# Reordering the Vector engine's work in the second layer's step (`step1` on DVE): the degree-weighted update of x, the layer-norm moments and the low-part subtractions

A Trainium2 kernel in raw Bass, reviewed for correctness before it was run.

## The reference

~~~python
import numpy as np
import jax
import jax.numpy as jnp
def _softmax(x, axis=-1):
    return jax.nn.softmax(x, axis=axis)
def _gelu(x):
    return jax.nn.gelu(x, approximate=True)
def _silu(x):
    return jax.nn.silu(x)
def _sigmoid(x):
    return jax.nn.sigmoid(x)
def _layernorm(x, axis=-1, eps=1e-05):
    m = jnp.mean(x, axis=axis, keepdims=True)
    v = jnp.var(x, axis=axis, keepdims=True)
    return (x - m) / jnp.sqrt(v + eps)
def _scatter_add(tgt, idx, src, axis=0):
    return tgt.at[idx].add(src)
def _segment_sum(src, seg, n):
    return jax.ops.segment_sum(src, seg, n)
kernel_name = 'mk_adj_preln_d4_adj_r2_c4ac04'
def setup_inputs(seed: int=0):
    np.random.seed(seed)
    _w = jnp.asarray
    def _rec_inputs():
        import jax
        import jax.numpy as jnp
        _gk = jax.random.key(seed)
        x = -0.0002928 + 1 * jax.random.normal(jax.random.fold_in(_gk, 1), (64, 128, 256), jnp.float32)
        _w = (1.0 + jnp.arange(128, dtype=jnp.float32)) ** (-0.5)
        _w = _w / _w.mean()
        _pij = jnp.clip(0.0625 * _w[:, None] * _w[None, :], 0.0, 1.0)
        _a = jax.random.uniform(jax.random.fold_in(_gk, 2), (128, 128)) < _pij
        adj = _a.astype(jnp.int32)
        return (x, adj)
    x, adj = _rec_inputs()
    def _L0_gnn_setup():
        import jax, jax.numpy as jnp
        import numpy as np
        D_MODEL = 256
        NUM_HEADS = 8
        D_HEAD = D_MODEL // NUM_HEADS
        B, N = (4, 1024)
        key = jax.random.key(seed)
        ks = jax.random.split(key, 10)
        s = 1.0 / np.sqrt(D_MODEL)
        inp = {'h': jax.random.normal(ks[0], (B, N, D_MODEL), dtype=jnp.float32), 'adj': jax.random.randint(ks[1], (N, N), 0, 2, dtype=jnp.int32), 'Wq': jax.random.uniform(ks[2], (D_MODEL, D_MODEL), jnp.float32, -s, s), 'bq': jax.random.uniform(ks[3], (D_MODEL,), jnp.float32, -s, s), 'Wk': jax.random.uniform(ks[4], (D_MODEL, D_MODEL), jnp.float32, -s, s), 'bk': jax.random.uniform(ks[5], (D_MODEL,), jnp.float32, -s, s), 'Wv': jax.random.uniform(ks[6], (D_MODEL, D_MODEL), jnp.float32, -s, s), 'bv': jax.random.uniform(ks[7], (D_MODEL,), jnp.float32, -s, s), 'Wo': jax.random.uniform(ks[8], (D_MODEL, D_MODEL), jnp.float32, -s, s), 'bo': jax.random.uniform(ks[9], (D_MODEL,), jnp.float32, -s, s)}
        return inp
    _L0_gnn_all = _L0_gnn_setup()
    _L0_gnn_in = {k: v for k, v in _L0_gnn_all.items() if k in ('Wq', 'bq', 'Wk', 'bk', 'Wv', 'bv', 'Wo', 'bo')}
    del _L0_gnn_all
    def _L1_gnn_setup():
        import jax, jax.numpy as jnp
        import numpy as np
        B, K, DIN, DOUT = (32, 64, 256, 256)
        key = jax.random.key(seed)
        k1, k2, k3, k4 = jax.random.split(key, 4)
        x = jax.random.normal(k1, (B, K, DIN), dtype=jnp.float32)
        adj = jax.random.randint(k2, (K, K), 0, 2, dtype=jnp.int32)
        W = jax.random.normal(k3, (DOUT, 2 * DIN), dtype=jnp.float32) * 0.02
        b = jax.random.normal(k4, (DOUT,), dtype=jnp.float32) * 0.02
        return {'x': x, 'adj': adj, 'W': W, 'b': b}
    _L1_gnn_all = _L1_gnn_setup()
    _L1_gnn_in = {k: v for k, v in _L1_gnn_all.items() if k in ('W', 'b')}
    del _L1_gnn_all
    def _L2_gnn_setup():
        import jax, jax.numpy as jnp
        import numpy as np
        LEAKY_ALPHA = 0.01
        NEG_INF = -1000000000.0
        LN_EPS = 1e-05
        def _gat_heads(x, adj, W, a):
            O = W.shape[-1]
            Wh = jnp.einsum('bnf,hfo->bhno', x, W)
            f1 = jnp.einsum('bhno,ho->bhn', Wh, a[:, :O])
            f2 = jnp.einsum('bhno,ho->bhn', Wh, a[:, O:])
            e = f1[:, :, :, None] + f2[:, :, None, :]
            e = jnp.where(e > 0, e, LEAKY_ALPHA * e)
            e = jnp.where(adj[None, None] > 0, e, NEG_INF)
            attn = jax.nn.softmax(e, axis=-1)
            return jnp.einsum('bhnm,bhmo->bhno', attn, Wh)
        key = jax.random.key(seed)
        ks = jax.random.split(key, 10)
        B, N, F_in, F_hid, H, F_out, D_ff = (8, 1024, 256, 256, 4, 256, 256)
        s = 0.05
        return {'enc_inputs': jax.random.normal(ks[0], (B, N, F_in), jnp.float32), 'adj': jax.random.randint(ks[1], (N, N), 0, 2, jnp.int32), 'W_heads': jax.random.normal(ks[2], (H, F_in, F_hid), jnp.float32) * s, 'a_heads': jax.random.normal(ks[3], (H, 2 * F_hid), jnp.float32) * s, 'W_out': jax.random.normal(ks[4], (H * F_hid, F_out), jnp.float32) * s, 'a_out': jax.random.normal(ks[5], (2 * F_out,), jnp.float32) * s, 'w1': jax.random.normal(ks[6], (F_out, D_ff), jnp.float32) * s, 'b1': jnp.zeros((D_ff,), jnp.float32), 'w2': jax.random.normal(ks[7], (D_ff, F_out), jnp.float32) * s, 'b2': jnp.zeros((F_out,), jnp.float32), 'ln_gamma': jnp.ones((F_out,), jnp.float32), 'ln_beta': jnp.zeros((F_out,), jnp.float32)}
    _L2_gnn_all = _L2_gnn_setup()
    _L2_gnn_in = {k: v for k, v in _L2_gnn_all.items() if k in ('W_heads', 'a_heads', 'W_out', 'a_out', 'w1', 'b1', 'w2', 'b2', 'ln_gamma', 'ln_beta')}
    del _L2_gnn_all
    def _L3_gnn_setup():
        import jax, jax.numpy as jnp
        import numpy as np
        B, N, F, F1 = (512, 75, 256, 128)
        NEG = -1000000000.0
        ALPHA = 0.2
        key = jax.random.key(seed)
        k1, k2, k3, k4 = jax.random.split(key, 4)
        X = jax.random.normal(k1, (B, N, F), dtype=jnp.float32)
        A = jax.random.randint(k2, (N, N), 0, 2, dtype=jnp.int32)
        W = jax.random.normal(k3, (F, F1), dtype=jnp.float32) * (1.0 / np.sqrt(F))
        a = jax.random.normal(k4, (2, F1, 1), dtype=jnp.float32) * (1.0 / np.sqrt(F1))
        return {'X': X, 'A': A, 'W': W, 'a': a}
    _L3_gnn_all = _L3_gnn_setup()
    _L3_gnn_in = {k: v for k, v in _L3_gnn_all.items() if k in ('W', 'a')}
    del _L3_gnn_all
    return {'x': x, 'adj': adj, 'L0_gnn_Wq': _L0_gnn_in['Wq'], 'L0_gnn_bq': _L0_gnn_in['bq'], 'L0_gnn_Wk': _L0_gnn_in['Wk'], 'L0_gnn_bk': _L0_gnn_in['bk'], 'L0_gnn_Wv': _L0_gnn_in['Wv'], 'L0_gnn_bv': _L0_gnn_in['bv'], 'L0_gnn_Wo': _L0_gnn_in['Wo'], 'L0_gnn_bo': _L0_gnn_in['bo'], 'L1_gnn_W': _L1_gnn_in['W'], 'L1_gnn_b': _L1_gnn_in['b'], 'L2_gnn_W_heads': _L2_gnn_in['W_heads'], 'L2_gnn_a_heads': _L2_gnn_in['a_heads'], 'L2_gnn_W_out': _L2_gnn_in['W_out'], 'L2_gnn_a_out': _L2_gnn_in['a_out'], 'L2_gnn_w1': _L2_gnn_in['w1'], 'L2_gnn_b1': _L2_gnn_in['b1'], 'L2_gnn_w2': _L2_gnn_in['w2'], 'L2_gnn_b2': _L2_gnn_in['b2'], 'L2_gnn_ln_gamma': _L2_gnn_in['ln_gamma'], 'L2_gnn_ln_beta': _L2_gnn_in['ln_beta'], 'L3_gnn_W': _L3_gnn_in['W'], 'L3_gnn_a': _L3_gnn_in['a']}
def reference(x, adj, L0_gnn_Wq, L0_gnn_bq, L0_gnn_Wk, L0_gnn_bk, L0_gnn_Wv, L0_gnn_bv, L0_gnn_Wo, L0_gnn_bo, L1_gnn_W, L1_gnn_b, L2_gnn_W_heads, L2_gnn_a_heads, L2_gnn_W_out, L2_gnn_a_out, L2_gnn_w1, L2_gnn_b1, L2_gnn_w2, L2_gnn_b2, L2_gnn_ln_gamma, L2_gnn_ln_beta, L3_gnn_W, L3_gnn_a):
    import jax
    import jax.numpy as jnp
    def _L0_gnn_ref(h, adj, Wq, bq, Wk, bk, Wv, bv, Wo, bo):
        import jax, jax.numpy as jnp
        import numpy as np
        D_MODEL = 256
        NUM_HEADS = 8
        D_HEAD = D_MODEL // NUM_HEADS
        B, N = (4, 1024)
        b, n, _ = h.shape
        def split_heads(x):
            return x.reshape(b, n, NUM_HEADS, D_HEAD).transpose(0, 2, 1, 3)
        q = split_heads(h @ Wq.T + bq)
        k = split_heads(h @ Wk.T + bk)
        v = split_heads(h @ Wv.T + bv)
        scale = 1.0 / np.sqrt(D_HEAD)
        scores = jnp.einsum('bhqd,bhkd->bhqk', q, k) * scale
        mask = (adj == 0)[None, None, :, :]
        scores = jnp.where(mask, -jnp.inf, scores)
        attn = jax.nn.softmax(scores, axis=-1)
        out = jnp.einsum('bhqk,bhkd->bhqd', attn, v)
        out = out.transpose(0, 2, 1, 3).reshape(b, n, D_MODEL)
        return out @ Wo.T + bo
    def _L1_gnn_ref(x, adj, W, b):
        import jax, jax.numpy as jnp
        import numpy as np
        B, K, DIN, DOUT = (32, 64, 256, 256)
        Din = x.shape[-1]
        Wi, Wj = (W[:, :Din], W[:, Din:])
        mi = jnp.einsum('bkd,od->bko', x, Wi)
        mj = jnp.einsum('bkd,od->bko', x, Wj)
        a = adj.astype(x.dtype)
        deg = a.sum(axis=1)
        out = deg[None, :, None] * (mi + b) + jnp.einsum('ij,bjo->bio', a, mj)
        return out
    def _L2_gnn_ref(enc_inputs, adj, W_heads, a_heads, W_out, a_out, w1, b1, w2, b2, ln_gamma, ln_beta):
        import jax, jax.numpy as jnp
        import numpy as np
        LEAKY_ALPHA = 0.01
        NEG_INF = -1000000000.0
        LN_EPS = 1e-05
        def _gat_heads(x, adj, W, a):
            O = W.shape[-1]
            Wh = jnp.einsum('bnf,hfo->bhno', x, W)
            f1 = jnp.einsum('bhno,ho->bhn', Wh, a[:, :O])
            f2 = jnp.einsum('bhno,ho->bhn', Wh, a[:, O:])
            e = f1[:, :, :, None] + f2[:, :, None, :]
            e = jnp.where(e > 0, e, LEAKY_ALPHA * e)
            e = jnp.where(adj[None, None] > 0, e, NEG_INF)
            attn = jax.nn.softmax(e, axis=-1)
            return jnp.einsum('bhnm,bhmo->bhno', attn, Wh)
        B, N, _ = enc_inputs.shape
        h = jax.nn.elu(_gat_heads(enc_inputs, adj, W_heads, a_heads))
        h = jnp.transpose(h, (0, 2, 1, 3)).reshape(B, N, -1)
        out = _gat_heads(h, adj, W_out[None], a_out[None])[:, 0]
        out = jax.nn.elu(out)
        ffn = jnp.maximum(out @ w1 + b1, 0.0) @ w2 + b2
        y = ffn + out
        mu = jnp.mean(y, axis=-1, keepdims=True)
        var = jnp.var(y, axis=-1, keepdims=True)
        return (y - mu) / jnp.sqrt(var + LN_EPS) * ln_gamma + ln_beta
    def _L3_gnn_ref(X, A, W, a):
        import jax, jax.numpy as jnp
        import numpy as np
        B, N, F, F1 = (512, 75, 256, 128)
        NEG = -1000000000.0
        ALPHA = 0.2
        h = jnp.einsum('bnf,fo->bno', X, W)
        att_self = jnp.einsum('bno,od->bnd', h, a[0])
        att_neigh = jnp.einsum('bno,od->bnd', h, a[1])
        e = att_self + jnp.swapaxes(att_neigh, 1, 2)
        e = jax.nn.leaky_relu(e, ALPHA)
        adj = A.astype(h.dtype)
        e = e + NEG * (1.0 - adj)[None, :, :]
        alpha = jax.nn.softmax(e, axis=-1)
        out = jnp.einsum('bij,bjo->bio', alpha, h)
        return jnp.concatenate([out, h], axis=-1)
    h = jnp.maximum(_layernorm(x, axis=-1), 0.0)
    x = x + _L0_gnn_ref(h, adj, L0_gnn_Wq, L0_gnn_bq, L0_gnn_Wk, L0_gnn_bk, L0_gnn_Wv, L0_gnn_bv, L0_gnn_Wo, L0_gnn_bo)
    h = jnp.maximum(_layernorm(x, axis=-1), 0.0)
    x = x + _L1_gnn_ref(h, adj, L1_gnn_W, L1_gnn_b)
    h = jnp.maximum(_layernorm(x, axis=-1), 0.0)
    x = x + _L2_gnn_ref(h, adj, L2_gnn_W_heads, L2_gnn_a_heads, L2_gnn_W_out, L2_gnn_a_out, L2_gnn_w1, L2_gnn_b1, L2_gnn_w2, L2_gnn_b2, L2_gnn_ln_gamma, L2_gnn_ln_beta)
    h = jnp.maximum(_layernorm(x, axis=-1), 0.0)
    x = x + _L3_gnn_ref(h, adj, L3_gnn_W, L3_gnn_a)
    return x
_drawn_inputs = setup_inputs
def setup_inputs(seed=0):
    import zlib
    import numpy as np
    out = dict(_drawn_inputs(seed))
    spreads = {'L2_gnn_b1': (0.0, 0.278),
     'L2_gnn_b2': (0.0, 0.1),
     'L2_gnn_ln_gamma': (1.0, 0.2),
     'L2_gnn_ln_beta': (0.0, 0.1)}
    factors = {'L0_gnn_Wq': 8.0,
     'L0_gnn_bq': 8.0,
     'L0_gnn_Wk': 8.0,
     'L0_gnn_bk': 8.0,
     'L0_gnn_bv': 2.716,
     'L2_gnn_a_heads': 5.153,
     'L2_gnn_a_out': 6.536,
     'L3_gnn_a': 4.387}
    for name, (base, spread) in spreads.items():
        noise = np.random.default_rng([zlib.crc32(name.encode()), seed]).standard_normal(out[name].shape)
        drawn = base * np.exp(spread * noise) if base else spread * noise
        out[name] = jnp.asarray(drawn.astype(out[name].dtype))
    for name, factor in factors.items():
        out[name] = (out[name] * factor).astype(out[name].dtype)
    return out
~~~

## The kernel before

This version passed the check below.

Parts that the change does not touch are left out, as marked.

~~~python
import numpy as np
import concourse.bass as bass
from concourse import mybir
from contextlib import ExitStack
FP32 = mybir.dt.float32
BF16 = mybir.dt.bfloat16
F32R = mybir.dt.float32r
INT32 = mybir.dt.int32
ALU = mybir.AluOpType
ACT = mybir.ActivationFunctionType
AX = mybir.AxisListType
N = 128
D = 256
KC = D // N
G = 2
H0, DH = 8, 32
H2 = 4
F3 = 128
LN_EPS = 1e-5
LEAK2, LEAK3 = 0.01, 0.2
NEG = -1e9
HIDE = -3e38
PHASES = 4
# ... lines 24 to 41 left out
PLACES = 7
DRAINING = 3
# ... lines 44 to 48 left out
LAST_BEGUN = PLACES * DRAINING - 2
def positive(n):
    return not isinstance(n, int) or n > 0
def build_program(nc, x, adj, L0_gnn_Wq, L0_gnn_bq, L0_gnn_Wk, L0_gnn_bk, L0_gnn_Wv, L0_gnn_bv, L0_gnn_Wo,
# ... lines 53 to 55 left out
    B = x.shape[0]
    NG = B // G
    GD = G * D
# ... lines 59 to 61 left out
    with ctx:
        def sb(name, shape, dt=FP32):
            return ctx.enter_context(nc.sbuf_tensor(name, shape, dt))
        def sem(name):
            return ctx.enter_context(nc.semaphore(name))
        x_all = sb("x_all", [N, B, D])
        wh_f = sb("wh_f", [N, KC, DH])
        ffn1 = sb("ffn1", [N, KC, D])
# ... lines 70 to 88 left out
        edge = sb("edge", [N, N])
        deg = sb("deg", [N, 1])
        edges = sb("edges", [N, 1])
        poison = sb("poison", [N, 1])
# ... lines 93 to 140 left out
        def taker(stack):
            return lambda name, shape, dt=FP32: stack.enter_context(nc.sbuf_tensor(name, shape, dt))
# ... lines 143 to 178 left out
        bank = [ctx.enter_context(nc.psum_tensor(f"bank{i}", [N, 512], FP32)) for i in range(8)]
# ... lines 180 to 204 left out
        class Pre:
            def __init__(self, k):
                self.stats = sem(f"stats{k}")
                self.norm = sem(f"norm{k}")
                self.h = sem(f"h{k}")
                self.bias = sem(f"bias{k}")
                self.x = sem(f"x_done{k}")
        pre = [Pre(k) for k in range(4)]
        def early(k, g):
            return k in (1, 2) and isinstance(g, int) and g < 2
# ... lines 215 to 219 left out
        def pre_dve(dve, k, at):
            there, k, g, p = pre_group(k, at, -2)
            if not there:
                return
            s = pre[k]
            if k == 0:
                dve.wait_ge(x_loaded[p], (g - p) * 8 + 16)
            if k == 3 or early(k, g):
                dve.wait_ge(pre[k - 1].x, g + 1)
            for c in range(G):
                last = nc.vector.bn_stats(st[:, p, c, :], x_all[:, bass.ds(g * G + c, 1), :].rearrange("p a d -> p (a d)"))
            last.then_inc(s.stats, 1)
        def stats_written(dve, k, at):
            there, k, g, p = pre_group(k, at, -2)
            if there:
                dve.wait_ge(pre[k].stats, g * 2 + 1)
        def moments_dve(k, at):
            there, k, g, p = pre_group(k, at, -2)
            if not there:
                return
            s = pre[k]
            for c in range(G):
                last = nc.vector.bn_aggr(mv[:, p, c, :], st[:, p, c, :])
            last.then_inc(s.stats, 1)
        def pre_pool(pool, k, at):
            there, k, g, p = pre_group(k, at, -2)
            if not there:
                return
            s = pre[k]
            pool.wait_ge(s.stats, g * 2 + 2)
            if early(k, g):
                pool.wait_ge(pre[k - 1].h, NG + g - 1)
            elif positive(g - 1):
                pool.wait_ge(s.h, g - 1)
            nc.gpsimd.tensor_tensor(var_eps[:, p, :], mv[:, p, :, 1], eps_tile[:, :], ALU.add).then_inc(s.norm, 1)
            pool.wait_ge(s.norm, g * 4 + 1)
            nc.gpsimd.tensor_tensor(rstd[:, p, :], var_eps[:, p, :], pow_half[:, :], ALU.pow).then_inc(s.norm, 1)
            pool.wait_ge(s.norm, g * 4 + 2)
            nc.gpsimd.tensor_tensor(mean_rstd[:, p, :], mv[:, p, :, 0], rstd[:, p, :], ALU.mult).then_inc(s.norm, 1)
            pool.wait_ge(s.norm, g * 4 + 3)
            nc.gpsimd.tensor_tensor(shift[:, p, :], mean_rstd[:, p, :], minus_one[:, :], ALU.mult).then_inc(s.norm, 1)
        def pre_act(act, k, at, lag=-1):
            there, k, g, p = pre_group(k, at, lag)
            if not there:
                return
            s = pre[k]
            act.wait_ge(s.norm, g * 4 + 4)
            for c in range(G):
                last = nc.scalar.activation(h[:, p, c, :], x_all[:, bass.ds(g * G + c, 1), :].rearrange("p a d -> p (a d)"),
                                            ACT.Relu, bias=shift[:, p, c:c + 1], scale=rstd[:, p, c:c + 1])
            last.then_inc(s.h, 1)
        def x_group(g):
            return x_all[:, bass.ds(g * G, G), :]
        def bias_pool(pool, k, at, row):
            there, g, p = at.group(0)
            if not there:
                return
            pool.wait_ge(pre[k].h, g + 1)
            nc.gpsimd.tensor_tensor(x_group(g), x_group(g), row[:, :, :].broadcast_to([N, G, D]), ALU.add).then_inc(pre[k].bias, 1)
        hT0_hi = sem("hT0_hi")
        hT0_lo = sem("hT0_lo")
# ... lines 281 to 305 left out
        mj_low = sem("mj_low")
        mi_added = sem("mi_added")
        o1_full = sem("o1_full")
        hT2_full = sem("hT2_full")
# ... lines 310 to 366 left out
        LATER_LOADS = []
# ... lines 368 to 383 left out
        ROWS_LOADED, LATER_LOADED = 16 * 5, 16 * len(LATER_LOADS)
        MASKS_DONE, BV_DONE, BO_DONE = 2, 3, 6
        LATE_FIRST = 4
        LATE_DONE = 4 + 8 * H2 + 4 + 1
        @block.sync
        def _(sp):
# ... lines 390 to 400 left out
            with sp.Fori(2, NG // 2) as i:
                for p in range(2):
                    sp.wait_ge(x_loaded[p], i * 16)
                    sp.dma_start(x_group(i * 2 + p), x_d[:, bass.ds((i * 2 + p) * G, G), :]).then_inc(x_loaded[p], 16)
            with sp.Fori(0, NG) as g:
                sp.wait_ge(pre[PHASES - 1].x, g + 1)
                sp.dma_start(out_d[:, bass.ds(g * G, G), :], x_group(g)).then_inc(out_stored, 16)
            sp.wait_ge(out_stored, NG * 16)
        @block.gpsimd
        def _(pool):
# ... lines 411 to 430 left out
            if PHASES > 2:
                def step2(at):
# ... lines 433 to 435 left out
                    if there:
                        pool.wait_ge(y_step, g * 3 + 3)
                        nc.gpsimd.tensor_tensor(var_y[:, :], mv_y[:, :, 1], eps_tile[:, :], ALU.add).then_inc(y_norm, 1)
                        pool.wait_ge(y_norm, g * 2 + 1)
                        nc.gpsimd.tensor_tensor(rstd_y[:, :], var_y[:, :], pow_half[:, :], ALU.pow).then_inc(y_norm, 1)
# ... lines 441 to 449 left out
        def _(dve):
# ... lines 451 to 469 left out
            def masks():
# ... lines 471 to 473 left out
                for i in range(4):
                    nc.vector.tensor_scalar(hide0[:, i, :], adj_f[:, :], 0.0, HIDE, ALU.is_equal, ALU.mult)
                link(nc.vector.tensor_scalar(edge[:, :], adj_f[:, :], 0.0, 0.0, ALU.not_equal, ALU.add, accum_out=edges[:, :]))
                assert count[0] == MASKS_DONE
            def value_bias():
# ... lines 479 to 481 left out
                for c in range(KC):
                    last = nc.vector.tensor_scalar(bv_wide[:, c, :], ones[:, :], bv_c[:, c:c + 1], None, ALU.mult)
                link(last)
                assert count[0] == BV_DONE
                link(nc.vector.reciprocal(poison[:, :], edges[:, :]))
                link(nc.vector.tensor_scalar(poison[:, :], poison[:, :], 0.0, None, ALU.mult))
            def output_bias():
                dve.wait_ge(weights_T, 5)
                link(nc.vector.tensor_tensor(bo_row[:, 0, :], bank[2][:, 0:D], bo_row[:, 0, :], ALU.add))
                assert count[0] == BO_DONE
            prod4 = prod[:, 0:KC * D].rearrange("p (c o) -> p c o", c=KC)
# ... lines 493 to 499 left out
            def late_masks():
                dve.wait_ge(later_loads_done, LATER_LOADED)
                for k in range(4):
                    nc.vector.tensor_scalar(hide2[:, k, :], adj_f[:, :], 0.0, HIDE, ALU.is_le, ALU.mult)
                late(nc.vector.reduce_sum(deg[:, :], adj_f[:, :], AX.X))
                late(nc.vector.tensor_scalar(degb_row[:, 0, :], degb_row[:, 0, :], deg[:, :], None, ALU.mult))
                late(nc.vector.tensor_scalar(neg3[:, :], adj_f[:, :], -1.0, 1.0, ALU.mult, ALU.add))
                late(nc.vector.tensor_scalar(neg3[:, :], neg3[:, :], NEG, None, ALU.mult))
            def late_product(t):
                j = t - LATE_FIRST
                if 0 <= j < 2 * H2:
                    late(nc.vector.tensor_tensor(prod4, wh[:, :, j % H2, :], av[:, j % H2, j // H2:j // H2 + 1, :].broadcast_to([N, KC, D]), ALU.mult))
                if 2 * H2 <= j < 4 * H2:
                    k = slice(j % H2 * KC, (j % H2 + 1) * KC)
                    late(nc.vector.tensor_tensor(prod4, wout[:, k, 0:D], a_out_rows[:, j // H2 - 2:j // H2 - 1, :].broadcast_to([N, KC, D]), ALU.mult))
                if 4 * H2 <= j < 4 * H2 + 2:
                    s = j - 4 * H2
                    late(nc.vector.tensor_tensor(prod3, w3[:, :, 0:F3], a3_rows[:, s:s + 1, :].broadcast_to([N, KC, F3]), ALU.mult))
            def late_sum(t):
                j = t - LATE_FIRST
# ... lines 520 to 533 left out
            def step0(at):
                f, g, p = at.group(0)
                b, gb, pb = at.group(1)
                def probs_T(r):
                    dve.wait_ge(pT0_full, gb * 4 + r + 1)
# ... lines 539 to 541 left out
                if f:
                    if not positive(g):
                        value_bias()
                    dve.wait_ge(k_full, g + 1)
                    if positive(g):
                        dve.wait_ge(s0_full, g * 4)
                    for c in range(KC):
                        last = nc.vector.tensor_scalar(kT[:, c], bank[0][:, c * 256:(c + 1) * 256].rearrange("p (c n) -> p c n", c=G),
                                                       bk_c[:, c:c + 1], None, ALU.add)
                    last.then_inc(k_ready, 1)
                if b:
                    probs_T(1)
                pre_dve(dve, 0, at)
                stats_written(dve, 0, at)
                if isinstance(at.t, int) and at.t == -1:
                    key_weights()
                if isinstance(at.t, int):
                    late_product(at.t)
                if b:
                    dve.wait_ge(p0_ready, gb * 4 + 4)
                    if positive(gb):
                        dve.wait_ge(rT_full, gb)
                    nc.vector.reciprocal(rsum0[:, :, :], sum0[:, pb]).then_inc(rsum0_step, 1)
                moments_dve(0, at)
                if b:
                    dve.wait_ge(rsum0_step, gb * 2 + 1)
                    nc.vector.tensor_scalar(rwide0[:, :, :].rearrange("p i (r e) -> p (i r) e", e=DH),
                                            rsum0[:, :, :].rearrange("p i r -> p (i r)").unsqueeze(2).broadcast_to([N, 4 * 4, DH]),
                                            poison[:, :], None, ALU.add).then_inc(rsum0_step, 1)
                    probs_T(3)
                n, gn, _ = at.group(-1)
                if n:
                    dve.wait_ge(hT0_hi, gn + 1)
                    nc.vector.tensor_tensor(hT_lo[:, :, :, :], bank[0][:, :].rearrange("p (k c n) -> p k c n", k=KC, c=G),
                                            hT_hi[:, :, :, :].bitcast(FP32), ALU.subtract).then_inc(hT0_lo, 1)
                if isinstance(at.t, int) and at.t == 3:
                    late_masks()
                if isinstance(at.t, int):
                    late_sum(at.t)
                if isinstance(at.t, int) and at.t == -1:
                    other_weights()
                    masks()
                if isinstance(at.t, int) and at.t == 0:
                    output_bias()
                if b:
                    dve.wait_ge(av_full, gb + 1)
                    dve.wait_ge(rT_ready, gb + 1)
                    if positive(gb):
                        dve.wait_ge(o_full, gb)
                    nc.vector.tensor_tensor(att0T[:, :, :, :], bank[2][:, :].rearrange("p (k c n) -> p k c n", k=KC, c=G),
                                            rsumT[:, :, :, :], ALU.mult).then_inc(aT_ready, 1)
                def top(r):
                    dve.wait_ge(s0_full, g * 4 + r + 1)
                    nc.vector.tensor_reduce(negtop0[:, r, :], bank[4 + r][:, :].rearrange("p (k n) -> p k n", k=4), AX.X,
                                            ALU.max, negate=True).then_inc(top0_step, 1)
                    dve.wait_ge(top0_step, g * 8 + 2 * r + 1)
                    nc.vector.tensor_scalar(negtop0[:, r, :], negtop0[:, r, :], float(DH) ** -0.5, None, ALU.mult).then_inc(top0_step, 1)
                if f:
                    if positive(g):
                        dve.wait_ge(p0_ready, g * 4)
                    for r in range(4):
                        top(r)
                if b and isinstance(gb, int) and gb == NG - 1:
                    low_weights1()
                if b:
                    dve.wait_ge(o_full, gb + 1)
                    dve.wait_ge(pre[0].bias, gb + 1)
                    nc.vector.tensor_tensor(x_group(gb), bank[3][:, :].rearrange("p (c d) -> p c d", c=G), x_group(gb),
                                            ALU.add).then_inc(pre[0].x, 1)
            run_steps(dve, NG, step0, deepest=LATE_FIRST + 4 * H2 + 3)
            assert late_count[0] == LATE_DONE
            def step1(at):
                n, gn, pn = at.group(-1)
                b, gb, pb = at.group(1)
                z, gz, pz = at.group(2)
                pre_dve(dve, 1, at)
                stats_written(dve, 1, at)
                if n:
                    dve.wait_ge(hT1_high, gn + 1)
                    if positive(gn - 1):
                        dve.wait_ge(m1_full, gn - 1)
                    nc.vector.tensor_tensor(hT1_lo[:, pn], bank[pn][:, :].rearrange("p (k c n) -> p k c n", k=KC, c=G),
                                            hT1_hi[:, pn].bitcast(FP32), ALU.subtract).then_inc(hT1_low, 1)
                moments_dve(1, at)
                if b:
                    dve.wait_ge(mj_high, gb + 1)
                    if positive(gb - 1):
                        dve.wait_ge(o1_full, gb - 1)
                    for c in range(G):
                        last = nc.vector.tensor_tensor(mj_lo[:, pb, c, :], bank[4 + 2 * pb + c][:, D:2 * D], mj_hi[:, pb, c, :].bitcast(FP32),
                                                       ALU.subtract)
                    last.then_inc(mj_low, 1)
                if b:
                    dve.wait_ge(pre[1].bias, gb + 1)
                    for c in range(G):
                        xs = x_all[:, bass.ds(gb * G + c, 1), :].rearrange("p a d -> p (a d)")
                        last = nc.vector.scalar_tensor_tensor(xs, bank[4 + 2 * pb + c][:, 0:D], deg[:, :], xs, ALU.mult, ALU.add)
                    last.then_inc(mi_added, 1)
                if z:
                    dve.wait_ge(o1_full, gz + 1)
                    dve.wait_ge(mi_added, gz + 1)
                    nc.vector.tensor_tensor(x_group(gz), bank[2 + pz][:, :].rearrange("p (c d) -> p c d", c=G), x_group(gz),
                                            ALU.add).then_inc(pre[1].x, 1)
                if isinstance(at.t, int) and 1 <= at.t <= 3:
                    lo, w, hi = ((wf_lo[:, :, DH:2 * DH], wh_f[:, :, :], wf_hi[:, :, DH:2 * DH]), (flat(ffn1_lo), flat(ffn1), flat(ffn1_hi)),
                                 (flat(ffn2_lo), flat(ffn2), flat(ffn2_hi)))[at.t - 1]
                    dve.wait_ge(w_hi, at.t)
                    nc.vector.tensor_tensor(lo, w, hi.bitcast(FP32), ALU.subtract).then_inc(w_lo, 1)
            if PHASES > 1:
                run_steps(dve, NG, step1, begun=-1)
            def step2(at):
                f, g, p = at.group(0)
                m, gm, pm = at.group(1)
                o2, go, po = at.group(2)
                l, gl, pl = at.group(3)
                e, ge, pe_ = at.group(4)
                def elu_head(i):
                    dve.wait_ge(hd2_exp, gm * 4 + i + 1)
                    nc.vector.tensor_scalar(em[:, i % 2], em[:, i % 2], 1.0, -1.0, ALU.min, ALU.add).then_inc(hd2_elu, 1)
                    dve.wait_ge(hd2_elu, gm * 8 + 2 * i + 1)
                    nc.vector.tensor_tensor(em[:, i % 2], bank[3 + i % 2][:, :].rearrange("p (k n) -> p k n", k=KC), em[:, i % 2],
                                            ALU.max).then_inc(hd2_elu, 1)
                def low_head(i, gm):
                    dve.wait_ge(hd2_hi, gm * 4 + i + 1)
                    nc.vector.tensor_tensor(headsT_lo[:, i].rearrange("p k c n -> p k (c n)"), em[:, i % 2],
                                            headsT_hi[:, i].rearrange("p k c n -> p k (c n)").bitcast(FP32), ALU.subtract).then_inc(hd2_lo, 1)
                def soft(c):
                    dve.wait_ge(scores2, g * 2 + c + 1)
                    nc.vector.scalar_tensor_tensor(probs[:, c], probs[:, c], LEAK2, probs[:, c], ALU.mult, ALU.max).then_inc(soft2, 1)
                    dve.wait_ge(soft2, g * 4 + c * 2 + 1)
                    nc.vector.tensor_reduce(negtop2[:, c, :], probs[:, c], AX.X, ALU.max, negate=True).then_inc(soft2, 1)
                def normalise(c):
                    dve.wait_ge(exp2, g * 2 + c + 1)
                    nc.vector.reciprocal(rsum2[:, c, :], sum2[:, c, :]).then_inc(soft2n, 1)
                    dve.wait_ge(soft2n, g * 4 + c * 2 + 1)
                    nc.vector.tensor_tensor(probs[:, c], probs[:, c], rsum2[:, c, :].unsqueeze(2).broadcast_to([N, H2, N]),
                                            ALU.mult).then_inc(soft2n, 1)
                def wh2_out():
                    dve.wait_ge(wo2_full, go * 4 + 4)
                    if positive(go - 1):
                        dve.wait_ge(at3_full, go - 1)
                    nc.vector.tensor_copy(wh2[:, po, 1, :], bank[6][:, 0:D + 2]).then_inc(wh2_dve, 1)
                if f:
                    dve.wait_ge(hT2_high, g + 1)
                    nc.vector.tensor_tensor(hT2_lo[:, :, :, :], bank[0][:, :].rearrange("p (k c n) -> p k c n", k=KC, c=G),
                                            hT2_hi[:, :, :, :].bitcast(FP32), ALU.subtract).then_inc(hT2, 1)
                if e:
                    dve.wait_ge(y_full, ge + 1)
                    if positive(ge):
                        dve.wait_ge(pre[2].x, ge)
                    nc.vector.tensor_tensor(y[:, :], bank[7][:, :].rearrange("p (c d) -> p c d", c=G),
                                            b2_row[:, :, :].broadcast_to([N, G, D]), ALU.add).then_inc(y_step, 1)
                if o2:
                    low_head(3, go)
                last_stage_step(at, 0, step3)
                if f:
                    dve.wait_ge(f_full, g + 1)
                    if positive(g):
                        dve.wait_ge(s2_full, g * 2)
                    nc.vector.tensor_copy(f_high[:, :], bank[0][0:64, 0:N]).then_inc(lr_step, 1)
                    dve.wait_ge(lr_step, g * 4 + 1)
                    nc.vector.scalar_tensor_tensor(f_part[:, :], f_high[:, :].bitcast(FP32), low_rows[0:64], bank[0][0:64, 0:N],
                                                   ALU.mult, ALU.add).then_inc(lr_step, 1)
                    dve.wait_ge(lr_step, g * 4 + 2)
                    nc.vector.tensor_scalar(left[:, :], f_part[:, :], left_mul[0:64], left_add[0:64], ALU.mult, ALU.add)
                    nc.vector.tensor_scalar(right_rows[:, :], f_part[:, :], right_mul[0:64], right_add[0:64],
                                            ALU.mult, ALU.add).then_inc(lr_step, 1)
                    dve.wait_ge(lr_step, g * 4 + 3)
                    nc.vector.tensor_tensor(right[:, :, :], right_rows[:, :].unsqueeze(1).broadcast_to([64, H2, N]),
                                            head_rows[0:64], ALU.mult).then_inc(lr_step, 1)
                    if not positive(g):
                        for half in range(2):
                            heads = slice(2 * half, 2 * half + 2)
# ... lines 715 to 717 left out
                if l:
                    dve.wait_ge(scores3, gl + 1)
                    nc.vector.scalar_tensor_tensor(t3[:, 0], t3[:, 0], LEAK2, t3[:, 0], ALU.mult, ALU.max).then_inc(top3, 1)
                    dve.wait_ge(top3, gl * 2 + 1)
                    nc.vector.tensor_reduce(negtop[:, :], t3[:, 0], AX.X, ALU.max, negate=True).then_inc(top3, 1)
# ... lines 723 to 730 left out
                if l:
# ... lines 732 to 734 left out
                    for c in range(G):
                        last = nc.vector.tensor_scalar(t3[:, 0, c, :], t3[:, 0, c, :], rsum3[:, c:c + 1], None, ALU.mult)
                    last.then_inc(p3_ready, 1)
                last_stage_step(at, 2, step3)
# ... lines 739 to 753 left out
                if m:
                    low_head(0, gm)
                moments_dve(2, at)
                if m:
                    low_head(1, gm)
                last_stage_step(at, 4, step3)
                if l:
                    dve.wait_ge(at3_exp, gl + 1)
                    nc.vector.tensor_scalar(em3[:, :, :, :], em3[:, :, :, :], 1.0, -1.0, ALU.min, ALU.add).then_inc(at3_elu, 1)
                    dve.wait_ge(at3_elu, gl * 2 + 1)
                    if positive(gl):
# ... lines 765 to 788 left out
                if e:
                    dve.wait_ge(y_step, ge * 3 + 3)
                    for c in range(G):
                        last = nc.vector.scalar_tensor_tensor(y[:, c, :], y[:, c, :], mv_y[:, c, 0:1], gamma_row[:, 0, :],
                                                              ALU.subtract, ALU.mult)
                    last.then_inc(yn_ready, 1)
                    dve.wait_ge(yn_ready, ge + 1)
                    dve.wait_ge(y_norm, ge * 2 + 2)
                    dve.wait_ge(pre[2].bias, ge + 1)
                    for c in range(G):
                        xs = x_all[:, bass.ds(ge * G + c, 1), :].rearrange("p a d -> p (a d)")
                        last = nc.vector.scalar_tensor_tensor(xs, y[:, c, :], rstd_y[:, c:c + 1], xs, ALU.mult, ALU.add)
                    last.then_inc(pre[2].x, 1)
                if o2:
                    wh2_out()
# ... lines 804 to 807 left out
            def step3(at):
# ... lines 809 to 813 left out
                if e:
                    dve.wait_ge(at4_full, ge + 1)
                    if positive(ge):
                        dve.wait_ge(pre[3].x, ge)
                    nc.vector.reciprocal(rsum4_c[:, :], sum4[:, pe_, :]).then_inc(rsum4, 1)
                if m:
                    dve.wait_ge(h3_ready, gm + 1)
                    xs = x_all[:, bass.ds(gm * G, G), F3:D]
                    nc.vector.tensor_tensor(xs, xs, h3[:, at.quarter(1), :, 0:F3], ALU.add)
                stats_written(dve, 3, at)
                if e:
                    dve.wait_ge(rsum4, ge + 1)
                    for c in range(G):
                        xs = x_all[:, bass.ds(ge * G + c, 1), 0:F3].rearrange("p a d -> p (a d)")
                        last = nc.vector.scalar_tensor_tensor(xs, bank[4][:, c * F3:(c + 1) * F3], rsum4_c[:, c:c + 1], xs, ALU.mult, ALU.add)
                    last.then_inc(pre[3].x, 1)
                moments_dve(3, at)
                if m:
                    dve.wait_ge(scores4, gm + 1)
                    nc.vector.scalar_tensor_tensor(t4[:, pm], t4[:, pm], LEAK3, t4[:, pm], ALU.mult, ALU.max).then_inc(soft4, 1)
                    dve.wait_ge(soft4, gm * 3 + 1)
                    nc.vector.tensor_tensor(t4[:, pm], t4[:, pm], neg3[:, :].unsqueeze(1).broadcast_to([N, G, N]), ALU.add).then_inc(soft4, 1)
                if m:
                    dve.wait_ge(soft4, gm * 3 + 2)
# ... lines 838 to 846 left out
        def _(act):
# ... lines 848 to 853 left out
            def step0(at):
                f, g, p = at.group(0)
                b, gb, pb = at.group(1)
                def probs_T(r):
                    act.wait_ge(pT0_full, gb * 4 + r + 1)
# ... lines 859 to 861 left out
                def exp(r, g, p):
# ... lines 863 to 865 left out
                    for i in range(4):
                        last = nc.scalar.activation(probs[:, r, i, :], bank[4 + r][:, i * N:(i + 1) * N], ACT.Exp,
                                                    bias=negtop0[:, r, i:i + 1], scale=float(DH) ** -0.5,
                                                    accum_out=sum0[:, p, i, r:r + 1])
                    last.then_inc(p0_ready, 1)
                if f:
# ... lines 872 to 876 left out
                    for c in range(KC):
                        last = nc.scalar.activation(qT[:, c], bank[1][:, c * 256:(c + 1) * 256].rearrange("p (c n) -> p c n", c=G),
                                                    ACT.Identity, bias=bq_c[:, c:c + 1])
                    last.then_inc(q_ready, 1)
                if b:
                    exp(2, gb, pb)
                    probs_T(0)
                    exp(3, gb, pb)
                n, gn, _ = at.group(-1)
                if f:
# ... lines 887 to 923 left out
            def step1(at):
                n, gn, pn = at.group(-1)
                b, gb, pb = at.group(1)
                if n:
                    act.wait_ge(hT1_full, gn + 1)
# ... lines 929 to 931 left out
                if b:
# ... lines 933 to 935 left out
                    for c in range(G):
                        last = nc.scalar.copy(mj_hi[:, pb, c, :], bank[4 + 2 * pb + c][:, D:2 * D])
                    last.then_inc(mj_high, 1)
                ahead, ga, _ = at.group(-2)
# ... lines 940 to 949 left out
            def step2(at):
# ... lines 951 to 974 left out
                def exp_scores(c):
                    act.wait_ge(soft2, g * 4 + c * 2 + 2)
                    for hh in range(H2):
                        last = nc.scalar.activation(probs[:, c, hh, :], probs[:, c, hh, :], ACT.Exp, bias=negtop2[:, c, hh:hh + 1],
                                                    accum_out=sum2[:, c, hh:hh + 1])
                    last.then_inc(exp2, 1)
# ... lines 981 to 1000 left out
                if l:
# ... lines 1002 to 1006 left out
                    for c in range(G):
                        last = nc.scalar.activation(t3[:, 0, c, :], bank[7][:, c * N:(c + 1) * N], ACT.Identity,
                                                    bias=wh2[:, pl, c, D:D + 1])
                    last.then_inc(scores3, 1)
                last_stage_step(at, 1, step3)
                if m:
                    exp_head(0)
                if l:
                    act.wait_ge(top3, gl * 2 + 2)
                    for c in range(G):
                        last = nc.scalar.activation(t3[:, 0, c, :], t3[:, 0, c, :], ACT.Exp, bias=negtop[:, c:c + 1],
                                                    accum_out=sum3[:, 0, c:c + 1])
                    last.then_inc(exp3, 1)
# ... lines 1020 to 1060 left out
                if l:
# ... lines 1062 to 1064 left out
                    for c in range(KC):
                        last = nc.scalar.activation(uT[:, c], bank[7][:, c * 256:(c + 1) * 256].rearrange("p (c n) -> p c n", c=G),
                                                    ACT.Relu, bias=b1_c[:, c:c + 1])
                    last.then_inc(u_relu, 1)
                if f:
# ... lines 1070 to 1079 left out
            def step3(at):
# ... lines 1081 to 1083 left out
                if m:
# ... lines 1085 to 1087 left out
                    for c in range(G):
                        last = nc.scalar.activation(t4[:, pm, c, :], bank[2][:, c * N:(c + 1) * N], ACT.Identity,
                                                    bias=h3[:, at.quarter(1), c, F3:F3 + 1])
                    last.then_inc(scores4, 1)
                if l:
# ... lines 1093 to 1105 left out
                if m:
# ... lines 1107 to 1109 left out
                    for c in range(G):
                        last = nc.scalar.activation(t4[:, pm, c, :], t4[:, pm, c, :], ACT.Exp, bias=negtop4[:, c:c + 1],
                                                    accum_out=sum4[:, pm, c:c + 1])
                    last.then_inc(exp4, 1)
# ... lines 1114 to 1116 left out
        def _(pe):
# ... lines 1118 to 1149 left out
            def step0(at):
                f, g, p = at.group(0)
                b, gb, pb = at.group(1)
                def project_T(dst, w_hi, w_lo):
                    for o in range(KC):
# ... lines 1155 to 1166 left out
                def probs_T(r):
# ... lines 1168 to 1170 left out
                    if positive(gb) and r == 1:
                        pe.wait_ge(pre[0].x, gb)
                    if r == 2:
                        pe.wait_ge(pT0_act, gb * 2 + 1)
# ... lines 1175 to 1204 left out
                if n:
                    pe.wait_ge(pre[0].h, gn + 1)
                    if positive(gn):
                        pe.wait_ge(k_ready, gn)
# ... lines 1209 to 1219 left out
                if b:
# ... lines 1221 to 1227 left out
                    for k in range(KC):
                        for c in range(G):
                            i = k * G + c
                            for r in range(4):
                                last = nc.tensor.matmul(bank[2][r * DH:(r + 1) * DH, i * N:(i + 1) * N], v1[:, pb, c, k * 4 + r, :],
                                                        probsT[:, r, i, :], start=True, stop=True)
                    last.then_inc(av_full, 1)
# ... lines 1235 to 1255 left out
            def step1(at):
                n, gn, pn = at.group(-1)
                f, g, p = at.group(0)
                b, gb, pb = at.group(1)
                if n:
                    pe.wait_ge(pre[1].h, gn + 1)
                    if positive(gn - 1):
                        pe.wait_ge(hT1_low, gn - 1)
                    transpose_group(bank[pn], h[:, pn]).then_inc(hT1_full, 1)
                if f:
                    pe.wait_ge(hT1_low, g + 1)
                    if positive(g - 1):
                        pe.wait_ge(mj_low, g - 1)
                        pe.wait_ge(mi_added, g - 1)
                    for c in range(G):
                        for k in range(KC):
# ... lines 1272 to 1275 left out
                if b:
                    pe.wait_ge(mj_low, gb + 1)
                    if positive(gb - 1):
                        pe.wait_ge(pre[1].x, gb - 1)
                    if isinstance(gb, int) and gb == 1:
                        pe.wait_ge(pre[0].x, NG)
                    for a, m in ((adjT_hi, mj_hi), (adjT_hi, mj_lo), (adjT_lo, mj_hi)):
                        last = nc.tensor.matmul(bank[2 + pb][:, :], a[:, :], m[:, pb].rearrange("p c d -> p (c d)"),
                                                start=(a is adjT_hi and m is mj_hi), stop=(a is adjT_lo))
                    last.then_inc(o1_full, 1)
# ... lines 1286 to 1289 left out
            def step2(at):
# ... lines 1291 to 1357 left out
                def scores():
# ... lines 1359 to 1361 left out
                    if not positive(g):
                        pe.wait_ge(pre[1].x, NG)
                    for c in range(G):
                        nc.tensor.matmul(bank[1 + c][:, :], ident_bf[:, :], hide2[:, :, :], start=True, stop=False)
# ... lines 1366 to 1397 left out
                if f:
                    pe.wait_ge(pre[2].h, g + 1)
                    if positive(g):
                        pe.wait_ge(lr_step, g * 4)
# ... lines 1402 to 1455 left out
            def step3(at):
# ... lines 1457 to 1481 left out
                if l:
                    pe.wait_ge(pT4_ready, gl + 1)
                    if positive(gl):
                        pe.wait_ge(pre[3].x, gl)
                    for c in range(G):
                        last = nc.tensor.matmul(bank[4][:, c * F3:(c + 1) * F3], p4T[:, c, :], h3[:, at.quarter(2), c, 0:F3], start=True, stop=True)
                    last.then_inc(at4_full, 1)
                if n:
                    pe.wait_ge(pre[3].h, gn + 1)
                    if positive(gn):
                        pe.wait_ge(hT3, gn)
# ... lines 1493 to 1508 left out
_INS = ['x', 'adj', 'L0_gnn_Wq', 'L0_gnn_bq', 'L0_gnn_Wk', 'L0_gnn_bk', 'L0_gnn_Wv', 'L0_gnn_bv', 'L0_gnn_Wo', 'L0_gnn_bo',
        'L1_gnn_W', 'L1_gnn_b', 'L2_gnn_W_heads', 'L2_gnn_a_heads', 'L2_gnn_W_out', 'L2_gnn_a_out', 'L2_gnn_w1', 'L2_gnn_b1',
        'L2_gnn_w2', 'L2_gnn_b2', 'L2_gnn_ln_gamma', 'L2_gnn_ln_beta', 'L3_gnn_W', 'L3_gnn_a']
def kernel(**inputs):
# ... lines 1513 to 1519 left out
    args = [nc.dram_tensor(name, a.shape, mybir.dt.from_np(a.dtype), kind="ExternalInput").ap() for name, a in arrays.items()]
    out = nc.dram_tensor("out_x", arrays["in_x"].shape, FP32, kind="ExternalOutput").ap()
# ... lines 1522 to 1524 left out
~~~

## The change

The change reorders DVE's work inside `step1`. The residual update `x += deg * mi` now runs as soon as its bias has been added, straight after the statistics, and fills the gap before the moments. `moments_dve` moves ahead of the `hT1_lo` subtraction, so GPSIMD can begin the next group's normalisation sooner. The arithmetic and the number of semaphore increments per group stay the same.

~~~diff
--- before.py
+++ after.py
@@ -615,29 +615,29 @@
                 b, gb, pb = at.group(1)
                 z, gz, pz = at.group(2)
                 pre_dve(dve, 1, at)
                 stats_written(dve, 1, at)
+                if b:
+                    dve.wait_ge(pre[1].bias, gb + 1)
+                    for c in range(G):
+                        xs = x_all[:, bass.ds(gb * G + c, 1), :].rearrange("p a d -> p (a d)")
+                        last = nc.vector.scalar_tensor_tensor(xs, bank[4 + 2 * pb + c][:, 0:D], deg[:, :], xs, ALU.mult, ALU.add)
+                    last.then_inc(mi_added, 1)
+                moments_dve(1, at)
                 if n:
                     dve.wait_ge(hT1_high, gn + 1)
                     if positive(gn - 1):
                         dve.wait_ge(m1_full, gn - 1)
                     nc.vector.tensor_tensor(hT1_lo[:, pn], bank[pn][:, :].rearrange("p (k c n) -> p k c n", k=KC, c=G),
                                             hT1_hi[:, pn].bitcast(FP32), ALU.subtract).then_inc(hT1_low, 1)
-                moments_dve(1, at)
                 if b:
                     dve.wait_ge(mj_high, gb + 1)
                     if positive(gb - 1):
                         dve.wait_ge(o1_full, gb - 1)
                     for c in range(G):
                         last = nc.vector.tensor_tensor(mj_lo[:, pb, c, :], bank[4 + 2 * pb + c][:, D:2 * D], mj_hi[:, pb, c, :].bitcast(FP32),
                                                        ALU.subtract)
                     last.then_inc(mj_low, 1)
-                if b:
-                    dve.wait_ge(pre[1].bias, gb + 1)
-                    for c in range(G):
-                        xs = x_all[:, bass.ds(gb * G + c, 1), :].rearrange("p a d -> p (a d)")
-                        last = nc.vector.scalar_tensor_tensor(xs, bank[4 + 2 * pb + c][:, 0:D], deg[:, :], xs, ALU.mult, ALU.add)
-                    last.then_inc(mi_added, 1)
                 if z:
                     dve.wait_ge(o1_full, gz + 1)
                     dve.wait_ge(mi_added, gz + 1)
                     nc.vector.tensor_tensor(x_group(gz), bank[2 + pz][:, :].rearrange("p (c d) -> p c d", c=G), x_group(gz),
~~~

## The check

The check is the build for the chip, then a run in the instruction-level simulator with its race detector on. The run must end, and the outputs must be finite and agree with the reference within bounds. The ways it can end:

A. it passes
B. a data race: two accesses to the same memory (SBUF, PSUM or DRAM) that nothing orders, a PSUM bank conflict among them
C. a semaphore race: a wait that different increments can meet, or an increment or clear that is not ordered with a wait and can change what the wait sees
D. deadlock or hang: instructions wait on each other for ever, whether the build finds the cycle, the simulator stops, or the run times out
E. NaN or inf turns up in an output or on the way
F. wrong values: finite, but they differ from the reference by more than the check allows
G. a read of memory that was never written or still holds another tile's data, or an access out of bounds
H. the build refuses the kernel: no space, an operand or instruction that the hardware rules do not allow, or a check of the builder such as low-precision accumulation
I. the chip stops the program with an error

## The review, before the run

**Notation.** At DVE trip t, the groups are n = t+1, b = t-1, z = t-2. PE in trip t transposes group t+1, writes mi and mj of group t into `bank[4 + 2*p + c]`, then computes o1 of group t-1.

**The moved update (least trusted place).** It reads `bank[4 + 2 * pb + c][:, 0:D]`, which PE writes as the mi half of group gb. The only wait in front of it is `dve.wait_ge(pre[1].bias, gb + 1)`. In the old order, `dve.wait_ge(mj_high, gb + 1)` came earlier in the same trip. ACT raises `mj_high` after copying columns D:2D of those banks, so that wait covered both PE's matmuls and ACT's read.

Does `bias` imply that the matmuls are done?
- `bias_pool` waits for `pre[k].h >= g + 1`, the normalised h of the group. That is an input of the matmuls, not their result.
- GPSIMD's other waits visible here are on `stats`, `h` and its own `norm`. They reach at most h of group t-1 by that point, which ACT made trips before its mj copy of group t-1.

Do DVE's earlier waits imply it?
- In trip t-1, `hT1_lo` waits for `m1_full >= gn - 1 = t-1`, which covers groups 0..t-2.
- Its `hT1_high >= t+1` proves PE's transpose of group t. PE issues that just before the matmuls of group t-1.
- `mj_high >= t-1` covers group t-2.
- z's `o1_full >= t-2` proves o1 of group t-3, which follows m1 of group t-2.
- None reaches m1 of group t-1. Waits that do, `m1_full >= t` (for t > 0) and `mj_high >= t` among them, all come after the read in trip t.

First trip with b: t = 1, gb = 0, banks 4 and 5. DVE has passed `hT1_high >= 2`, and the `m1_full` wait was skipped because gn-1 was 0. It then needs `pre[1].bias >= 1`, which asks only for h of group 0. PE's write of mi for group 0 into banks 4 and 5 and DVE's read have no path between them. If DVE wins, it reads old contents of those banks or an unfinished sum.

**Second conflict on the same banks.** ACT's `nc.scalar.copy(mj_hi[:, pb, c, :], bank[4 + 2 * pb + c][:, D:2 * D])` for the same group is also unordered with the DVE read. The Trainium skill's PSUM page says two engines on one bank and quadrant collide even at disjoint columns, reads against reads included. A wait on `m1_full` alone would therefore still leave ACT and DVE in one bank; `mj_high` closed both.

**Checked and found safe.**
- Bank reuse: PE waits for `mj_low >= g-1` and `mi_added >= g-1` before rewriting the parity. Both still follow the reads they stand for.
- `mj_lo` still waits for `mj_high >= gb+1`, and for `o1_full >= gb-1` before overwriting its buffer.
- `hT1_lo` keeps its `hT1_high` and `m1_full` waits.
- x: bias, then mi, then o1 is kept by `bias >= gb+1` and `mi_added >= gz+1`. The statistics read group t+2, a different slice.
- Moments: `stats_written` still precedes `moments_dve`, and `stats` still rises by two per group in the same order.
- Counts: one increment per group of `mi_added`, `hT1_low` and `mj_low`, all from DVE, as before.
- Deadlock: moments in trip t now follow `bias >= t`, raised in GPSIMD's trip t-1. That needs moments from no later than DVE's trip t-2 and an h already made, so there is no cycle.
- Shapes, dtypes and operands are unchanged, so the build has no new reason to refuse.

Wrong values could follow from stale mi, but a race detector would name the unordered PSUM access first. A pass would need an ordering wait in a part not shown, and every wait visible on DVE, ACT and GPSIMD falls one group short.

Chances: A 4%, B 88%, C 2%, D 1%, E 1%, F 2%, G 1%, H 0%, I 1%.

Forecast: B.

## The result

The version failed with a data race.

~~~text
PsumBankConflict: PSUM bank conflict (core 0): DVE READ(bank4) and the earlier PE WRITE(bank4) both use PSUM bank 4, partitions 0-31, and nothing orders them: the earlier instruction is PE instruction #3241 and engine DVE is only synchronized with PE instructions through #3235. Two engines may not access one 2048-byte PSUM bank within the same 32-partition quadrant at the same time, reads included and whether or not their bytes overlap (here partitions 0-127 on PE and 0-127 on DVE): the bank is one single-ported RAM per partition and the hardware does not arbitrate. On trn2 the NEFF runs to completion and NRT reports TRAINIUM_NC_ERROR_TYPE_PSUM_COLLISION (NRT_EXEC_COMPLETED_WITH_ERR, code 1004), a colliding read can return corrupted data and a colliding Activation or DVE write is mostly dropped; measured for every pairing of a PE write, an Activation read or write and a DVE read or write in one block, clean across quadrants and across banks. Order the two with a semaphore wait, or put them on different banks. (neuron-cc's scheduler fences such pairs, in a pass concourse does not run; Tile serializes the accesses to each PSUM bank.)
Prior Instruction I-7979 :  PE Matmult out=[dt.float32@bank4_set:[[512, 128], [1, 512]]] in=[dt.float32r@w1T_hi_set+512:[[1024, 128], [1, 512]], dt.float32r@hT1_lo_set+256:[[1024, 128], [1, 128]]] start_tensor_calc=False stop_tensor_calc=True tile_size=(128, 128) tile_position=(0, 0) 
Current Instruction I-2536 : DVE TensorScalarPtr wait:S[bias1]>=1 out=[dt.float32@x_all_set:[[16384, 128], [1, 256]]] in=[dt.float32@bank4_set:[[512, 128], [1, 256]], dt.float32@deg_set:[[1, 128], [1, 1]], dt.float32@x_all_set:[[16384, 128], [1, 256]]] op0=AluOpType.mult reverse0=False op1=AluOpType.add reverse1=False apply_transpose=False is_tensor_scalar_addr=False is_scalar_tensor_tensor=True is_tensor_tensor_scan=False negate_second_output=False 
~~~

## The repair

A later version passed the same check. Against the failing version:

~~~diff
--- before.py
+++ after.py
@@ -610,44 +610,44 @@
                                             ALU.add).then_inc(pre[0].x, 1)
             run_steps(dve, NG, step0, deepest=LATE_FIRST + 4 * H2 + 3)
             assert late_count[0] == LATE_DONE
             def step1(at):
                 n, gn, pn = at.group(-1)
                 b, gb, pb = at.group(1)
                 z, gz, pz = at.group(2)
                 pre_dve(dve, 1, at)
                 stats_written(dve, 1, at)
-                if b:
-                    dve.wait_ge(pre[1].bias, gb + 1)
-                    for c in range(G):
-                        xs = x_all[:, bass.ds(gb * G + c, 1), :].rearrange("p a d -> p (a d)")
-                        last = nc.vector.scalar_tensor_tensor(xs, bank[4 + 2 * pb + c][:, 0:D], deg[:, :], xs, ALU.mult, ALU.add)
-                    last.then_inc(mi_added, 1)
+                if z:
+                    dve.wait_ge(o1_full, gz + 1)
+                    dve.wait_ge(mi_added, gz + 1)
+                    nc.vector.tensor_tensor(x_group(gz), bank[2 + pz][:, :].rearrange("p (c d) -> p c d", c=G), x_group(gz),
+                                            ALU.add).then_inc(pre[1].x, 1)
                 moments_dve(1, at)
                 if n:
                     dve.wait_ge(hT1_high, gn + 1)
                     if positive(gn - 1):
                         dve.wait_ge(m1_full, gn - 1)
                     nc.vector.tensor_tensor(hT1_lo[:, pn], bank[pn][:, :].rearrange("p (k c n) -> p k c n", k=KC, c=G),
                                             hT1_hi[:, pn].bitcast(FP32), ALU.subtract).then_inc(hT1_low, 1)
                 if b:
                     dve.wait_ge(mj_high, gb + 1)
                     if positive(gb - 1):
                         dve.wait_ge(o1_full, gb - 1)
                     for c in range(G):
                         last = nc.vector.tensor_tensor(mj_lo[:, pb, c, :], bank[4 + 2 * pb + c][:, D:2 * D], mj_hi[:, pb, c, :].bitcast(FP32),
                                                        ALU.subtract)
                     last.then_inc(mj_low, 1)
-                if z:
-                    dve.wait_ge(o1_full, gz + 1)
-                    dve.wait_ge(mi_added, gz + 1)
-                    nc.vector.tensor_tensor(x_group(gz), bank[2 + pz][:, :].rearrange("p (c d) -> p c d", c=G), x_group(gz),
-                                            ALU.add).then_inc(pre[1].x, 1)
+                if b:
+                    dve.wait_ge(pre[1].bias, gb + 1)
+                    for c in range(G):
+                        xs = x_all[:, bass.ds(gb * G + c, 1), :].rearrange("p a d -> p (a d)")
+                        last = nc.vector.scalar_tensor_tensor(xs, bank[4 + 2 * pb + c][:, 0:D], deg[:, :], xs, ALU.mult, ALU.add)
+                    last.then_inc(mi_added, 1)
                 if isinstance(at.t, int) and 1 <= at.t <= 3:
                     lo, w, hi = ((wf_lo[:, :, DH:2 * DH], wh_f[:, :, :], wf_hi[:, :, DH:2 * DH]), (flat(ffn1_lo), flat(ffn1), flat(ffn1_hi)),
                                  (flat(ffn2_lo), flat(ffn2), flat(ffn2_hi)))[at.t - 1]
                     dve.wait_ge(w_hi, at.t)
                     nc.vector.tensor_tensor(lo, w, hi.bitcast(FP32), ALU.subtract).then_inc(w_lo, 1)
             if PHASES > 1:
                 run_steps(dve, NG, step1, begun=-1)
             def step2(at):
                 f, g, p = at.group(0)
~~~

## Which parts matter

Each of these was run through the same check:

- only the part of the repair at lines 619 to 624 (from `if b:`) of the failing version: deadlocked ("DeadlockException: Deadlock detected! / simulate(): machine quiescent with 35 timeline(s) still parked — deadlock: /   core 0 I-10836: parked on SemWait { wait: SyncWait { sync_type: semaphore, id: 136, ant_name: Some("x_done3"), wait_mode: sem_ge_reg, wait_value: None, wait_reg: Some("SP_tmp_125") }, receive_overhead_ns: 0 }")
- only the part of the repair at lines 640 to 644 (from `if z:`) of the failing version: failed with a data race, as before

## Why

**The fault.** The change moved the update of x by `deg` times mi to the top of `step1`. There the only wait of its own in front of the PSUM read is `dve.wait_ge(pre[1].bias, gb + 1)`. The read itself is `bank[4 + 2 * pb + c][:, 0:D]`, which PE fills with the mi half of group gb. `bias` says that GPSIMD has added the bias row to x. `bias_pool` waits only for `pre[k].h`, an input of PE's matmuls, so it says nothing about their result.

**How the message arises.** The DVE instruction waits for `S[bias1]>=1`, so gb + 1 = 1 and gb = 0. Since `b` is `at.group(1)`, that is trip 1. With c = 0 and pb = 0 the bank is 4, as reported.

- In trip 0, DVE's `hT1_lo` block had gn = 1. It waited for `hT1_high >= 2`, which depends on PE's transpose of group 1. Its `m1_full` wait was skipped, because gn - 1 was 0.
- In PE's `step1` the `if n:` transpose stands directly before the `if f:` matmuls. So in PE's trip 0 the transpose of group 1 precedes the matmuls of group 0 into banks 4 and 5.
- DVE's knowledge of PE therefore ends at that transpose. This fits "only synchronized with PE instructions through #3235". The conflicting write, #3241, reads `hT1_lo_set+256` and has `stop_tensor_calc=True`, as the last matmul of one accumulation would. The matmul lines are left out, so the reading of the six numbers #3236 to #3241 is an inference.

Among the waits that would have covered the write are `m1_full >= gn - 1` (trip 1: 1) and `mj_high >= gb + 1` (also 1). Both stand in trip 1, but after the read.

**The repair.** Its first part (lines 619 to 624) removes the early update and puts the `z` block there. Its second part (lines 640 to 644) puts the update back after `mj_lo`, where the `z` block was. After `mj_high`, ACT has finished copying `D:2D` of the same two banks, and ACT could copy only what PE had finished. One wait therefore orders DVE behind both PE's write and ACT's read. This is real ordering, so it cures the fault.

**What the runs of parts decide.**
- The second part alone still races, because the early read remains. It also applies the update twice.
- The first part alone deadlocks, for a reason of its own: no update is left, so nothing increments `mi_added`. In DVE's trip 2 the early `z` block reaches `dve.wait_ge(mi_added, gz + 1)` with gz = 0 and waits for an increment whose only line is gone. The parked `x_done3` wait named in the message is SP waiting for the last layer's x before it stores a group, at the far end of the chain.

So the cure is taking the update out of the early place and restoring it after `mj_high`. Moving the `z` block forward would not by itself cure the race, since trip 1, where the conflict was reported, has no z group. The block can stand there: it keeps its `o1_full` wait, and `mi_added` for gz was raised in the previous trip. The earlier `moments_dve` is kept by the passing version, so it was not at fault.

**Not settled.** A smaller repair would return the update to its old place after `mj_lo` and leave `z` late (not run). Putting `dve.wait_ge(mj_high, gb + 1)` before the early update might also serve (not run). The conflict with ACT's copy, read from the code, was not reported; the run stopped at the PE conflict.

## On a chip

Yes, it can do harm: the Trainium skill's PSUM page says that a PE write and a Vector read in one bank and quadrant at once raise `PSUM_COLLISION`, with status 1004 and wrong data in the read. By the code alone, a DVE read that came early would also take an unfinished or old mi sum into x. Whether the two meet on a given run depends on timing, which nothing shown measures.

## The review in hindsight

The review was right, in letter and in place. The deciding step was asking what each remaining wait proves about PE, instead of stopping at the presence of a wait: "Its `hT1_high >= t+1` proves PE's transpose of group t. PE issues that just before the matmuls of group t-1." With the skipped `m1_full` wait at gn - 1 = 0, this gave trip 1, group 0 and banks 4 and 5 before any run. The tool named bank 4, `S[bias1]>=1` and a sync point six PE instructions short of the write.

It also saw that `mj_high` had closed two conflicts, one with PE and one with ACT, so that `m1_full` alone would leave the second. The repair does put the update behind `mj_high`. The ACT conflict itself is read from the code; no run reported it.

## What to carry to other kernels

When a PSUM read moves up within an engine's step, list every wait it used to follow, including waits that belong to a neighbouring block: here `mj_high`, in front of the `mj_lo` subtraction, also guarded the mi read. For each wait that remains, name the last instruction of the producing engine that it proves finished, and compare that with the write. Count all engines on the same bank and quadrant, even at other columns, since the skill's PSUM page makes reads collide too. Test the first trip with real numbers, because conditions such as `positive(gn - 1)` drop waits there.
